# Two-layer GNN kernel: narrower target windows, one-hots built on ScalarE, and source picks compared directly against per-partition node numbers

A Trainium2 kernel in raw Bass, reviewed for correctness before it was run.

## The reference

~~~python
import numpy as np
import jax
import jax.numpy as jnp
def _softmax(x, axis=-1):
    return jax.nn.softmax(x, axis=axis)
def _gelu(x):
    return jax.nn.gelu(x, approximate=True)
def _silu(x):
    return jax.nn.silu(x)
def _sigmoid(x):
    return jax.nn.sigmoid(x)
def _layernorm(x, axis=-1, eps=1e-05):
    m = jnp.mean(x, axis=axis, keepdims=True)
    v = jnp.var(x, axis=axis, keepdims=True)
    return (x - m) / jnp.sqrt(v + eps)
def _scatter_add(tgt, idx, src, axis=0):
    return tgt.at[idx].add(src)
def _segment_sum(src, seg, n):
    return jax.ops.segment_sum(src, seg, n)
kernel_name = 'mk_gnn_preln_d2_gnn_r8_0fe3b5'
def setup_inputs(seed: int=0):
    np.random.seed(seed)
    _w = jnp.asarray
    def _rec_inputs():
        import jax
        import jax.numpy as jnp
        _gk = jax.random.key(seed)
        x = -0.0005121 + 1.001 * jax.random.normal(jax.random.fold_in(_gk, 1), (6250, 64), jnp.float32)
        src = jax.random.randint(jax.random.fold_in(_gk, 2), (200000,), 0, 6250, jnp.int32)
        dst = jnp.minimum((6250 * jax.random.uniform(jax.random.fold_in(_gk, 3), (200000,)) ** 2.0).astype(jnp.int32), 49999)
        _o = jnp.argsort(dst, stable=True)
        src = src[_o]
        dst = dst[_o]
        edge_attr_64 = -2.25437e-05 + 0.999858 * jax.random.normal(jax.random.fold_in(_gk, 12), (200000, 64), jnp.float32)
        edge_weight = jax.random.uniform(jax.random.fold_in(_gk, 13), (200000,), jnp.float32, 0.0, 1)
        return (x, src, dst, edge_attr_64, edge_weight)
    x, src, dst, edge_attr_64, edge_weight = _rec_inputs()
    def _L0_gnn_setup():
        import jax, jax.numpy as jnp
        import numpy as np
        N_NODES = 6250
        N_EDGES = 100000
        D_IN = 64
        D_OUT = 64
        key = jax.random.key(seed)
        k_x, k_src, k_dst, k_w, k_b = jax.random.split(key, 5)
        x = jax.random.normal(k_x, (N_NODES, D_IN), dtype=jnp.float32)
        edge_src = jax.random.randint(k_src, (N_EDGES,), 0, N_NODES, dtype=jnp.int64)
        edge_dst = jax.random.randint(k_dst, (N_EDGES,), 0, N_NODES, dtype=jnp.int64)
        edge_w = jnp.ones((N_EDGES,), dtype=jnp.float32)
        W = jax.random.normal(k_w, (D_IN, D_OUT), dtype=jnp.float32) * (1.0 / np.sqrt(D_IN))
        b = jax.random.normal(k_b, (D_OUT,), dtype=jnp.float32) * 0.01
        return {'x': x, 'edge_src': edge_src, 'edge_dst': edge_dst, 'edge_w': edge_w, 'W': W, 'b': b}
    _L0_gnn_all = _L0_gnn_setup()
    _L0_gnn_in = {k: v for k, v in _L0_gnn_all.items() if k in ('W', 'b')}
    del _L0_gnn_all
    def _L1_gnn_setup():
        import jax, jax.numpy as jnp
        import numpy as np
        N_NODES = 12500
        N_EDGES = 125000
        D_NODE = 64
        D_EDGE = 64
        key = jax.random.key(seed)
        ks = jax.random.split(key, 8)
        node_features = jax.random.normal(ks[0], (N_NODES, D_NODE), dtype=jnp.float32)
        edge_features = jax.random.normal(ks[1], (N_EDGES, D_EDGE), dtype=jnp.float32)
        src = jax.random.randint(ks[2], (N_EDGES,), 0, N_NODES)
        tgt = jax.random.randint(ks[3], (N_EDGES,), 0, N_NODES)
        fan_msg = D_NODE + D_EDGE
        W_msg = jax.random.uniform(ks[4], (fan_msg, D_NODE), dtype=jnp.float32, minval=-1.0 / np.sqrt(fan_msg), maxval=1.0 / np.sqrt(fan_msg))
        b_msg = jnp.zeros((D_NODE,), dtype=jnp.float32)
        W_upd = jax.random.uniform(ks[5], (D_NODE, D_NODE), dtype=jnp.float32, minval=-1.0 / np.sqrt(D_NODE), maxval=1.0 / np.sqrt(D_NODE))
        b_upd = jnp.zeros((D_NODE,), dtype=jnp.float32)
        eps = jnp.zeros((1,), dtype=jnp.float32)
        return {'node_features': node_features, 'edge_features': edge_features, 'W_msg': W_msg, 'b_msg': b_msg, 'W_upd': W_upd, 'b_upd': b_upd, 'eps': eps, 'src': src, 'tgt': tgt}
    _L1_gnn_all = _L1_gnn_setup()
    _L1_gnn_in = {k: v for k, v in _L1_gnn_all.items() if k in ('W_msg', 'b_msg', 'W_upd', 'b_upd', 'eps')}
    del _L1_gnn_all
    return {'x': x, 'src': src, 'dst': dst, 'edge_attr_64': edge_attr_64, 'edge_weight': edge_weight, 'L0_gnn_W': _L0_gnn_in['W'], 'L0_gnn_b': _L0_gnn_in['b'], 'L1_gnn_W_msg': _L1_gnn_in['W_msg'], 'L1_gnn_b_msg': _L1_gnn_in['b_msg'], 'L1_gnn_W_upd': _L1_gnn_in['W_upd'], 'L1_gnn_b_upd': _L1_gnn_in['b_upd'], 'L1_gnn_eps': _L1_gnn_in['eps']}
def reference(x, src, dst, edge_attr_64, edge_weight, L0_gnn_W, L0_gnn_b, L1_gnn_W_msg, L1_gnn_b_msg, L1_gnn_W_upd, L1_gnn_b_upd, L1_gnn_eps):
    import jax
    import jax.numpy as jnp
    def _L0_gnn_ref(x, edge_src, edge_dst, edge_w, W, b):
        import jax, jax.numpy as jnp
        import numpy as np
        N_NODES = 6250
        N_EDGES = 100000
        D_IN = 64
        D_OUT = 64
        h = x @ W + b
        msgs = edge_w[:, None] * h[edge_src]
        agg = jax.ops.segment_sum(msgs, edge_dst, num_segments=N_NODES)
        deg = jax.ops.segment_sum(edge_w, edge_dst, num_segments=N_NODES)
        agg = agg / (deg[:, None] + 1e-06)
        return jax.nn.relu(agg)
    def _L1_gnn_ref(node_features, edge_features, W_msg, b_msg, W_upd, b_upd, eps, src, tgt):
        import jax, jax.numpy as jnp
        import numpy as np
        N_NODES = 12500
        N_EDGES = 125000
        D_NODE = 64
        D_EDGE = 64
        src_feats = node_features[src]
        msg_in = jnp.concatenate([src_feats, edge_features], axis=-1)
        messages = jax.nn.gelu(msg_in @ W_msg + b_msg)
        agg = jax.ops.segment_sum(messages, tgt, num_segments=node_features.shape[0])
        h = (1.0 + eps) * node_features + agg
        out = jax.nn.gelu(h @ W_upd + b_upd)
        return out
    h = jnp.maximum(_layernorm(x, axis=-1), 0.0)
    x = x + _L0_gnn_ref(h, src, dst, edge_weight, L0_gnn_W, L0_gnn_b)
    h = jnp.maximum(_layernorm(x, axis=-1), 0.0)
    x = x + _L1_gnn_ref(h, edge_attr_64, L1_gnn_W_msg, L1_gnn_b_msg, L1_gnn_W_upd, L1_gnn_b_upd, L1_gnn_eps, src, dst)
    return x
_drawn_inputs = setup_inputs
def setup_inputs(seed=0):
    import zlib
    import numpy as np
    out = dict(_drawn_inputs(seed))
    spreads = {'L1_gnn_b_msg': (0.0, 0.1), 'L1_gnn_b_upd': (0.0, 0.382)}
    factors = {'edge_weight': 3.58, 'L0_gnn_b': 8.0}
    for name, (base, spread) in spreads.items():
        noise = np.random.default_rng([zlib.crc32(name.encode()), seed]).standard_normal(out[name].shape)
        drawn = base * np.exp(spread * noise) if base else spread * noise
        out[name] = jnp.asarray(drawn.astype(out[name].dtype))
    for name, factor in factors.items():
        out[name] = (out[name] * factor).astype(out[name].dtype)
    return out
~~~

## The kernel before

This version passed the check below.

Parts that the change does not touch are left out, as marked.

~~~python
import concourse.bass as bass
from concourse import mybir
from contextlib import ExitStack
def two_layer_gnn(
    nc: bass.Bass,
    x: bass.AP,
    src: bass.AP,
    dst: bass.AP,
    edge_attr: bass.AP,
    edge_weight: bass.AP,
    W0: bass.AP,
    b0: bass.AP,
    W_msg: bass.AP,
    b_msg: bass.AP,
    W_upd: bass.AP,
    b_upd: bass.AP,
    eps: bass.AP,
    out: bass.AP,
):
    fp32 = mybir.dt.float32
    i32 = mybir.dt.int32
    u16 = mybir.dt.uint16
# ... lines 23 to 25 left out
    ALU = mybir.AluOpType
    ACT = mybir.ActivationFunctionType
    AX = mybir.AxisListType
    N, D = x.shape
    E = src.shape[0]
    P = 128
    PN = 125
    KN = 5
    CHUNK = PN * KN
    NC = N // CHUNK
    assert NC * CHUNK == N
    J = 8
    G = P * J
    SLOTS = 4
    NG = -(-E // G)
    NG = -(-NG // SLOTS) * SLOTS
    BODIES = NG // SLOTS
    LAST = NG - 1
    assert (NG - 1) * G < E <= NG * G
    TWICE = NG * G - E
    assert TWICE % J == 0
    WIN = 128
    MAXW = -(-N // WIN)
    DA = D + 1
    HALF = (P, NG - P)
    LN_EPS = 1e-5
    DEG_EPS = 1e-6
    NK = NC * KN
    JG = J - 1
    EXTRA = 2
    JP = [[JG - (layer == 0 and s == EXTRA) for s in range(SLOTS)] for layer in range(2)]
    SPLIT = 3
    PAIRS = NG // 2
    PE2 = 2 * P
    PE3 = 3 * P
    h0_table = nc.dram_tensor("h0_table", (N, D), fp32, kind="Internal").ap()
    p1_table = nc.dram_tensor("p1_table", (N, D), fp32, kind="Internal").ap()
    last_src = nc.dram_tensor("last_src", (2, NG, P), u16, kind="Internal").ap()
    x_view = x.rearrange("(c p k) d -> p c (k d)", p=PN, k=KN)
    out_view = out.rearrange("(c p k) d -> p c (k d)", p=PN, k=KN)
    h0_view = h0_table.rearrange("(c p k) d -> p c (k d)", p=PN, k=KN)
    p1_view = p1_table.rearrange("(c p k) d -> p c (k d)", p=PN, k=KN)
    UC = 2
    UNITS = NC // UC
    UN = UC * KN
    UQ = UN // 2
    UD = UN * D
    BANK = 512
    assert UC * UNITS == NC and UQ == 5
    CONSTS = 7
    ctx = ExitStack()
    with ctx:
        def sb(name, shape, dt=fp32):
            return ctx.enter_context(nc.sbuf_tensor(name, shape, dt))
        def sem(name):
            return ctx.enter_context(nc.semaphore(name))
        ident = sb("ident", [P, P])
        iota = sb("iota", [P, WIN])
        ones_row = sb("ones_row", [1, P])
        W0_sb = sb("W0_sb", [DA, DA])
        W1a_sb = sb("W1a_sb", [P, P])
        bm_bc = sb("bm_bc", [PN, D])
        W1b_sb = sb("W1b_sb", [P, P])
        Wu_sb = sb("Wu_sb", [DA, D])
        eps_sb = sb("eps_sb", [P, 1])
        scale1 = sb("scale1", [P, 1])
        node_k = sb("node_k", [PN, KN, PE3], i16)
        parts = sb("parts", [PN, NK, SPLIT * D], bf16)
        src_bc = sb("src_bc", [PN, 2, PE3], u16)
        src_off = sb("src_off", [PN, KN, PE3 + 16], i16)
        pick_all = sb("pick_all", [P, NK * (PE3 + PE2)], bf16)
        pick = [[pick_all[:, 0:NK * w].rearrange("p (n e) -> p n e", n=NK),
                 pick_all[:, NK * PE3:NK * (PE3 + PE2)].rearrange("p (n e) -> p n e", n=NK)] for w in (PE3, PE2)]
        flat_f = pick_all[:, :].bitcast(fp32)
        flat_i = pick_all[:, :].bitcast(i32)
        def prep(flat, n):
            return flat[:, n * 2 * G:(n + 1) * 2 * G].rearrange("p (h e) -> p h e", h=2)
        iota_i = flat_i[:, 10 * G:10 * G + WIN]
        node_i = flat_i[0:PN, 10 * G + WIN:10 * G + WIN + KN]
        src_raw, dst_raw = prep(flat_i, 0), prep(flat_i, 1)
        src_f, dst_f, w_raw = prep(flat_f, 2), prep(flat_f, 3), prep(flat_f, 4)
        src_last = sb("src_last", [P, 2, 2, P], u16)
        src_tab = sb("src_tab", [P, NG * J], u16)
        dw_tab = sb("dw_tab", [P, NG, 2, J])
        stat = sb("stat", [P, 2, 4])
        stat_i = sb("stat_i", [P, 2, 1], i32)
        row_f = sb("row_f", [1, 3, NG])
        minus_row = sb("minus_row", [1, NG])
        row_i = sb("row_i", [1, NG, 4], i32)
        base_bc = sb("base_bc", [P, NG])
        x_sb = sb("x_sb", [PN, NC, KN * D])
        h_sb = sb("h_sb", [PN, NC, KN * D])
        sq = sb("sq", [PN, 2, UC, KN * D])
        ln_m = sb("ln_m", [PN, 4, NK])
        ln_eps = sb("ln_eps", [PN, 1])
# ... lines 121 to 134 left out
        ps = ctx.enter_context(nc.psum_tensor("ps", [P, 8, 512], fp32))
# ... lines 136 to 176 left out
        s_seed = sem("sums_seeded")
        s_scale = sem("scale_ready")
        s_ones = sem("sums_row_of_ones")
        s_last = sem("last_sources_ready")
        s_lastw = sem("last_sources_written")
        s_bc = [[sem(f"src_broadcast{n}_{i}") for i in range(2)] for n in range(2)]
        s_off = [sem("src_offset0_ready"), sem("src_offset1_ready")]
        s_pick = [sem("pick0_ready"), sem("pick1_ready")]
        s_picked = [sem("picked0"), sem("picked1")]
        s_prow = [sem("picked_rows0_ready"), sem("picked_rows1_ready")]
        s_half = sem("pick0_half_ready")
        s_xused = sem("extra_half_picked")
        s_xpicked = sem("extra_picked")
# ... lines 190 to 194 left out
        s_tab = sem("table1_multiplied")
        s_tabc = sem("table1_copied")
        s_idx = [sem(f"idx_ready{s}") for s in range(SLOTS)]
        s_gat = [sem(f"gathered{s}") for s in range(SLOTS)]
        s_ea = [sem(f"edge_attr_loaded{s}") for s in range(SLOTS)]
        s_dw = [sem("dw0_ready"), sem("dw1_ready")]
        s_oh = [sem("onehot0_ready"), sem("onehot1_ready")]
        s_win = [sem("window0_summed"), sem("window1_summed")]
        s_acc = [sem("window0_added"), sem("window1_added")]
        s_more_dw = [sem("more_dw0_ready"), sem("more_dw1_ready")]
        s_more_oh = [sem("more_onehot0_ready"), sem("more_onehot1_ready")]
        s_more_win = [sem("more_window0_summed"), sem("more_window1_summed")]
        s_more_acc = [sem("more_window0_added"), sem("more_window1_added")]
        s_done = sem("group1_summed")
        s_passed = sem("waits_passed")
        s_et = sem("edge_attr_transposed")
# ... lines 211 to 229 left out
        def _(sp):
# ... lines 231 to 236 left out
            def load_edges(to, a, loaded):
                sp.dma_start(to[:, 0, :], a[0:P * G].rearrange("(r e) -> r e", e=G)).then_inc(loaded, 16)
                sp.dma_start(to[0:HALF[1] - 1, 1, :],
                             a[P * G:LAST * G].rearrange("(r e) -> r e", e=G)).then_inc(loaded, 16)
                sp.dma_start(to[HALF[1] - 1:HALF[1], 1, :],
                             a[E - G:E].rearrange("(r e) -> r e", e=G)).then_inc(loaded, 16)
            load_edges(src_raw, src, s_src)
            load_edges(dst_raw, dst, s_dst)
            load_edges(w_raw, edge_weight, s_wt)
            def load_bc(layer, q, i):
                v = last_src[1].rearrange("g e -> (g e)")[bass.ds(q * PE2, PE2)].rearrange("(a n) -> a n", a=1)
                sp.dma_start(src_bc[:, i, 0:PE2], v.to_broadcast([PN, PE2])).then_inc(s_bc[layer][i], 16)
                if layer == 0 and i == 0:
                    v = last_src[0].rearrange("g e -> (g e)")[bass.ds((q + EXTRA // 2) * PE2, P)].rearrange(
                        "(a n) -> a n", a=1)
                    sp.dma_start(src_bc[:, i, PE2:PE3], v.to_broadcast([PN, P])).then_inc(s_bc[layer][i], 16)
            for u in range(UNITS):
                sp.wait_ge(s_h[0], u + 1)
                sp.dma_start(unit(h0_view, u), unit(h_sb, u)).then_inc(s_tabw[0], 16)
            sp.wait_ge(s_last, 1)
            sp.dma_start(last_src[:, 0:P, :].rearrange("t g e -> g t e"), src_last[:, 0, :, :]).then_inc(s_lastw, 16)
            sp.dma_start(last_src[:, P:NG, :].rearrange("t g e -> g t e"),
                         src_last[0:HALF[1], 1, :, :]).then_inc(s_lastw, 16)
            sp.wait_ge(s_lastw, 32)
            for i in range(2):
                load_bc(0, i, i)
            sp.wait_ge(s_const, CONSTS)
            sp.dma_start(W0_sb[0:D, 0:D], W0).then_inc(s_w, 16)
            sp.dma_start(W0_sb[D:DA, 0:D], b0.rearrange("(a n) -> a n", a=1)).then_inc(s_w, 16)
            sp.dma_start(bm_bc[:, :], b_msg.rearrange("(a n) -> a n", a=1).to_broadcast([PN, D])).then_inc(s_w, 16)
            for h in range(2):
                sp.dma_start(W1a_sb[h * D:(h + 1) * D, h * D:(h + 1) * D], W_msg[0:D, :]).then_inc(s_w, 16)
                sp.dma_start(W1b_sb[h * D:(h + 1) * D, h * D:(h + 1) * D], W_msg[D:2 * D, :]).then_inc(s_w, 16)
            sp.dma_start(Wu_sb[0:D, :], W_upd).then_inc(s_w, 16)
            sp.dma_start(Wu_sb[D:DA, :], b_upd.rearrange("(a n) -> a n", a=1)).then_inc(s_w, 16)
            sp.dma_start(eps_sb[:, :], eps.rearrange("(a n) -> a n", a=1).to_broadcast([P, 1])).then_inc(s_w, 16)
            def load_ea(g, s):
                at = E - G if isinstance(g, int) and g == LAST else g * G
# ... lines 275 to 306 left out
            for c in range(0, NC, 2):
                sp.wait_ge(s_fin, c + 2)
                sp.dma_start(out_view[:, c:c + 2, :], h_sb[:, c:c + 2, :]).then_inc(s_out, 16)
            sp.wait_ge(s_out, NC // 2 * 16)
        @block.gpsimd
        def _(pool):
            nc.gpsimd.memset(ident[:, :], 0.0).then_inc(s_identf, 1)
            pool.wait_ge(s_identf, 1)
            nc.gpsimd.affine_select(out=ident[:, :], in_=ident[:, :], compare_op=ALU.not_equal, fill=1.0,
                                    base=0, pattern=[[-1, P]], channel_multiplier=1).then_inc(s_const, 1)
            nc.gpsimd.iota(iota_i[:, :], pattern=[[1, WIN]], base=0, channel_multiplier=0).then_inc(s_const, 1)
            nc.gpsimd.memset(rows[:, :, :, D:DA], 1.0).then_inc(s_const, 1)
            nc.gpsimd.iota(node_i[:, :], pattern=[[1, KN]], base=0,
                           channel_multiplier=KN).then_inc(s_const, 1)
            nc.gpsimd.memset(sums_sb[:, :], 0.0).then_inc(s_zero, 1)
            pool.wait_ge(s_src, 48)
            nc.gpsimd.tensor_copy(src_f[:, 0, :], src_raw[:, 0, :])
            nc.gpsimd.tensor_copy(src_f[0:HALF[1], 1, :], src_raw[0:HALF[1], 1, :]).then_inc(s_srcf, 1)
            pool.wait_ge(s_dst, 48)
            nc.gpsimd.tensor_copy(dst_f[:, 0, :], dst_raw[:, 0, :])
            nc.gpsimd.tensor_copy(dst_f[0:HALF[1], 1, :], dst_raw[0:HALF[1], 1, :]).then_inc(s_dstf, 1)
            for layer, table in ((0, h0_table), (1, p1_table)):
                if layer == 1:
                    pool.wait_ge(s_agg, UNITS)
                    nc.gpsimd.memset(sums_sb[D:DA, :], 1.0).then_inc(s_ones, 1)
                pool.wait_ge(s_tabw[layer], UNITS * 16)
                with pool.Fori(layer * BODIES + 1, (layer + 1) * BODIES + 1) as turn:
                    for s in range(SLOTS):
                        pool.wait_ge(s_const, CONSTS)
                        pool.wait_ge(s_idx[s], turn)
                        pool.wait_ge(s_used[s], turn)
                        for j in range(JP[layer][s]):
                            nc.gpsimd.indirect_dma_start(
# ... lines 340 to 343 left out
        def _(act):
            def copy_dw(layer, g, slot):
                nc.scalar.copy(dw[:, slot, :, :].rearrange("p q j -> p (q j)"),
                               dw_tab[:, bass.ds(g, 1), :, :].rearrange("p a q j -> p (a q j)")).then_inc(s_dw[layer], 1)
            def copy_idx(g, s):
                nc.scalar.copy(idx[:, s, :], src_tab[:, bass.ds(g * J, J)]).then_inc(s_idx[s], 1)
            def square(layer, u):
                act.wait_ge(s_sub[layer], u + 1)
                if u >= 2:
                    act.wait_ge(s_var[layer], u - 1)
                nc.scalar.activation(sq[:, u % 2, :, :], unit(h_sb, u), ACT.Square).then_inc(s_sq[layer], 1)
            def root(layer, u):
                at = slice(u * UN, (u + 1) * UN)
                act.wait_ge(s_var[layer], u + 1)
                nc.scalar.activation(ln_m[:, 2, at], ln_m[:, 1, at], ACT.Sqrt, bias=ln_eps[:, 0:1],
                                     scale=1.0 / D).then_inc(s_std[layer], 1)
            def high(layer, u):
                nc.scalar.copy(split_to(u)[:, :, 0:D], rows3(unit(h_sb, u))).then_inc(s_hi[layer], 1)
            def middle(layer, u):
                act.wait_ge(s_rest[layer], u + 1)
                nc.scalar.copy(split_to(u)[:, :, D:2 * D], rows3(sq[:, u % 2, :, :])).then_inc(s_mid[layer], 1)
            def take(first, to, done):
                for half in range(2):
                    r = HALF[half]
                    act.wait_ge(s_tr, first + half + 1)
                    for m in range(2):
                        last = nc.scalar.copy(
                            to[:, 4 * m:4 * m + 4, half * P:half * P + r],
                            psR[half][:, m, :].rearrange("p (j g) -> p j g", g=P)[:, :, 0:r])
                    last.then_inc(done, 1)
            for u in range(UNITS + 1):
                if u < UNITS:
                    square(0, u)
                if u:
                    root(0, u - 1)
            act.wait_ge(s_src, 48)
            nc.scalar.copy(src_last[:, 0, :, :], src_raw[:, 0, :].rearrange("r (p j) -> r j p", j=J)[:, JG - 1:J, :])
            nc.scalar.copy(src_last[0:HALF[1], 1, :, :],
                           src_raw[0:HALF[1], 1, :].rearrange("r (p j) -> r j p", j=J)[:, JG - 1:J, :]).then_inc(s_last, 1)
            take(0, src_tab[:, :].rearrange("p (g j) -> p j g", j=J), s_srct)
            act.wait_ge(s_srct, 2)
            for s in range(SLOTS):
                copy_idx(s, s)
            act.wait_ge(s_h[0], UNITS)
            for u in range(UNITS):
                high(0, u)
            take(2, dw_tab[:, :, 0, :].rearrange("p g j -> p j g"), s_dwt)
            for u in range(UNITS):
                middle(0, u)
            take(4, dw_tab[:, :, 1, :].rearrange("p g j -> p j g"), s_dwt)
            act.wait_ge(s_tables, 1)
            act.wait_ge(s_dwt, 4)
            for s in range(2):
                copy_dw(0, s, s)
            def first(b, last_body):
                for s in range(SLOTS):
                    g = b * SLOTS + s
                    act.wait_ge(s_gat[s], (b + 1) * (16 * JP[0][s]))
                    if last_body:
                        copy_idx(s, s)
                    else:
                        copy_idx((b + 1) * SLOTS + s, s)
                    act.wait_ge(s_done, g + 1)
                    if last_body and s >= 2:
                        copy_dw(1, s - 2, s - 2)
                    else:
                        copy_dw(0, g + 2, (s + 2) % SLOTS)
                    act.wait_ge(s_dw[0], g + 1)
                    act.wait_ge(s_prow[0], g + 2)
                    if s == EXTRA:
                        act.wait_ge(s_xrow, b + 1)
                    for j in range(J):
                        last = nc.scalar.activation(wrows[:, s % 2, j, :], rows[:, s, j, :], ACT.Copy,
# ... lines 417 to 420 left out
            first(BODIES - 1, True)
            act.wait_ge(s_scale, 1)
            for u in range(UNITS + 2):
                if u >= 2:
                    v = u - 2
                    act.wait_ge(s_ht, v + 1)
                    if v >= 2:
                        act.wait_ge(s_tab, v - 1)
                    nc.scalar.copy(hT[:, v % 2, 0:4 * PN], psH[:, 0, 0:4 * PN])
                    nc.scalar.copy(hT[:, v % 2, 4 * PN:5 * PN], psH[:, 1, 0:PN]).then_inc(s_htc, 1)
                if u < UNITS:
                    square(1, u)
                if 1 <= u <= UNITS:
                    root(1, u - 1)
                if u >= 2:
                    act.wait_ge(s_htc, v + 1)
                    for n in range(UN):
                        last = nc.scalar.activation(
                            nodes_of(v * UN + n), hT[n % 2 * D:(n % 2 + 1) * D, v % 2, n // 2 * PN:(n // 2 + 1) * PN],
                            ACT.Copy, scale=scale1[n % 2 * D:(n % 2 + 1) * D, 0:1])
                    last.then_inc(s_seed, 1)
            act.wait_ge(s_picked[0], NG)
            for u in range(UNITS):
                act.wait_ge(s_tabc, u + 1)
                high(1, u)
                if u:
                    middle(1, u - 1)
            middle(1, UNITS - 1)
            def message(b, s):
                act.wait_ge(s_et, b * SLOTS + (s + 1))
                nc.scalar.copy(eT[:, :], psT[:, :]).then_inc(s_etc, 1)
                act.wait_ge(s_used[s], b + (1 + BODIES + 1))
                act.wait_ge(s_done, b * SLOTS + (NG + s + 1))
                nc.scalar.activation(msg[:, s % 2, :], pre[:, s % 2, :], ACT.Gelu_apprx_tanh).then_inc(s_msg, 1)
            with act.Fori(0, BODIES - 1) as b:
                for s in range(SLOTS):
                    message(b, s)
                    copy_dw(1, b * SLOTS + (s + 2), (s + 2) % SLOTS)
# ... lines 459 to 463 left out
            for c in range(NC):
                act.wait_ge(s_fin_mm, c + 1)
                nc.scalar.activation(h_sb[:, c, :], psN[c % 2][0:PN, 0:KN * D], ACT.Gelu_apprx_tanh).then_inc(s_fin_g, 1)
        @block.tensor
        def _(pe):
            pe.wait_ge(s_const, CONSTS)
            def turn(a, half, to):
                r = HALF[half]
                v = a[0:r, half, :].rearrange("r (p j) -> r j p", j=J)
# ... lines 473 to 495 left out
            for half in range(2):
                pe.wait_ge(s_dwt, half + 1)
                turn(w_raw, half, psR[half])
            def gather(layer, b, s, shift):
                g = b * SLOTS + (s + shift)
                pair = 2 * b + (s + shift) // 2
# ... lines 502 to 509 left out
            def extra(q):
# ... lines 511 to 513 left out
                return last
            def next_extra(b, s, last_body):
                if s == 0:
                    extra(2)
# ... lines 518 to 523 left out
                elif s == 3 and not last_body:
                    extra(1).then_inc(s_xused, 1)
            def windows(layer, b, s, lhs, width):
                g = b * SLOTS + s
                pe.wait_ge(s_oh[layer], b * SLOTS + (s + 1))
                pe.wait_ge(s_acc[layer], b * SLOTS + (s + 1))
                def product(done):
# ... lines 531 to 546 left out
            pe.wait_ge(s_tables, 1)
            def first(b, last_body):
                for s in range(SLOTS):
                    if not (last_body and s == SLOTS - 1):
# ... lines 551 to 556 left out
            first(BODIES - 1, True)
            pe.wait_ge(s_done, NG + 2)
            pe.wait_ge(s_acc[0], NG + 2)
            pe.wait_ge(s_w, 16 * 10)
            def sums_product(sums, c, W, width, to):
                v = sums[:, c * CHUNK:(c + 1) * CHUNK].rearrange("f (p k) -> f k p", k=KN)
                for k in range(KN):
# ... lines 564 to 566 left out
            for u in range(UNITS + 2):
# ... lines 568 to 573 left out
                if u >= 2:
# ... lines 575 to 590 left out
                    last.then_inc(s_tab, 1)
            def edge_transpose(b, s, shift):
                slot = (s + shift) % SLOTS
                g = b * SLOTS + (s + shift)
                pe.wait_ge(s_ea[slot], (b + (s + shift) // SLOTS + 1) * 16)
                if shift:
                    pe.wait_ge(s_etc, g)
# ... lines 598 to 600 left out
                last.then_inc(s_et, 1)
            def edge_product(b, s, shift):
                g = b * SLOTS + (s + shift)
                pe.wait_ge(s_etc, g + 1)
# ... lines 605 to 614 left out
            edge_product(0, 0, 0)
            def second(b, last_body):
                for s in range(SLOTS):
                    if not (last_body and s == SLOTS - 1):
# ... lines 619 to 625 left out
            second(BODIES - 1, True)
            pe.wait_ge(s_done, 2 * NG + 2)
            pe.wait_ge(s_ones, 1)
            pe.wait_ge(s_acc[1], NG + 2)
# ... lines 630 to 634 left out
        def _(dve):
            at = [0, 0]
            def meta(ins):
                at[0] += 1
                ins.then_inc(s_dvm, 1)
# ... lines 640 to 662 left out
            def normed(layer, u):
                dve.wait_ge(s_std[layer], u + 1)
                step(nc.vector.reciprocal(m(3, u), m(2, u)))
                nc.vector.scalar_tensor_tensor(out=rows3(unit(h_sb, u)), in0=rows3(unit(h_sb, u)), scalar=0.0,
                                               in1=mb(3, u), op0=ALU.max, op1=ALU.mult).then_inc(s_h[layer], 1)
            def rest(layer, u):
                dve.wait_ge(s_hi[layer], u + 1)
                if u >= 2:
                    dve.wait_ge(s_parts[layer], u - 1)
                nc.vector.tensor_tensor(rows3(sq[:, u % 2, :, :]), rows3(unit(h_sb, u)), split_to(u)[:, :, 0:D],
                                        ALU.subtract).then_inc(s_rest[layer], 1)
            def low(layer, u):
                dve.wait_ge(s_mid[layer], u + 1)
                nc.vector.tensor_tensor(split_to(u)[:, :, 2 * D:3 * D], rows3(sq[:, u % 2, :, :]),
                                        split_to(u)[:, :, D:2 * D], ALU.subtract).then_inc(s_parts[layer], 1)
            for u in range(UNITS + 2):
                if u < UNITS:
                    dve.wait_ge(s_x[u], 16)
                    centre(0, u)
                if u >= 2:
                    normed(0, u - 2)
                if 1 <= u <= UNITS:
                    variance(0, u - 1)
            dve.wait_ge(s_const, CONSTS)
            meta(nc.vector.tensor_copy(iota[:, :], iota_i[:, :]))
            meta(nc.vector.tensor_copy(node_k[:, :, :], node_i[:, :].unsqueeze(2).to_broadcast([PN, KN, PE3])))
            meta(nc.vector.memset(minus_row[:, :], -1.0))
            dve.wait_ge(s_dstf, 1)
            for half in range(2):
                r = HALF[half]
                nc.vector.tensor_reduce(stat[0:r, half, 0:1], dst_f[0:r, half, :], AX.X, ALU.min)
                meta(nc.vector.tensor_reduce(stat[0:r, half, 1:2], dst_f[0:r, half, :], AX.X, ALU.max))
                meta(nc.vector.tensor_tensor(stat[0:r, half, 2:3], stat[0:r, half, 1:2], stat[0:r, half, 0:1],
                                             ALU.subtract))
                meta(nc.vector.tensor_copy(stat_i[0:r, half, :], stat[0:r, half, 2:3]))
                meta(nc.vector.tensor_scalar(stat_i[0:r, half, :], stat_i[0:r, half, :], 7, None,
                                             ALU.logical_shift_right))
                last = nc.vector.tensor_scalar_add(stat[0:r, half, 3:4], stat_i[0:r, half, :], 1.0)
            last.then_inc(s_stats, 1)
            dve.wait_ge(s_stat_t, 1)
            meta(nc.vector.tensor_copy(row_f[:, 0:2, :],
                                       psS[0:1, :].rearrange("a (q g) -> a q g", q=2)[:, :, 0:NG]))
            nc.vector.tensor_tensor_scan(row_f[:, 2, :], row_f[:, 1, :], minus_row[:, :], 0.0,
                                         ALU.add, ALU.add).then_inc(s_rowf, 1)
            dve.wait_ge(s_rowf, 1)
            meta(nc.vector.scalar_tensor_tensor(out=row_f[:, 2, :], in0=row_f[:, 2, :], scalar=1.0,
                                                in1=row_f[:, 1, :], op0=ALU.add, op1=ALU.subtract))
            meta(nc.vector.tensor_copy(row_i[:, :, 0:3].rearrange("a g q -> a q g"), row_f[:, :, :]))
            rest(0, 0)
            rest(0, 1)
            dve.wait_ge(s_base_ps, 1)
            meta(nc.vector.tensor_copy(base_bc[:, :], psS[:, 0:NG]))
            dve.wait_ge(s_dwt, 2)
            meta(nc.vector.tensor_tensor(dw_tab[:, :, 0, :], dw_tab[:, :, 0, :],
                                         base_bc[:, :].unsqueeze(2).to_broadcast([P, NG, J]), ALU.subtract))
            nc.vector.memset(dw_tab[0:TWICE // J, LAST, 0, :], -1e6).then_inc(s_tables, 1)
            def onehots(slot, done):
                nc.vector.tensor_tensor(onehot[:, slot % 2, :, :], iota[:, :].unsqueeze(1).to_broadcast([P, J, WIN]),
                                        dw[:, slot, 0, :].unsqueeze(2).to_broadcast([P, J, WIN]),
                                        ALU.is_equal).then_inc(done, 1)
            def first_onehots(layer, b, s, shift):
                dve.wait_ge(s_dw[layer], b * SLOTS + (s + shift + 1))
                onehots((s + shift) % SLOTS, s_oh[layer])
            def width(layer, i):
                return PE3 if layer == 0 and i == 0 else PE2
            def offsets(layer, i, turn, q):
                w = width(layer, i)
                dve.wait_ge(s_bc[layer][i], turn * (32 if w == PE3 else 16))
                nc.vector.tensor_tensor(src_off[:, :, 0:w], src_bc[:, i, 0:w].unsqueeze(1).to_broadcast([PN, KN, w]),
                                        node_k[:, :, 0:w], ALU.subtract).then_inc(s_off[layer], 1)
                dve.wait_ge(s_off[layer], q + 1)
            def pick_half(layer, i, half):
                w = width(layer, i)
                for c in range(half * NC // 2, (half + 1) * NC // 2):
                    last = nc.vector.tensor_scalar(pick[layer][i][0:PN, c * KN:(c + 1) * KN, :], src_off[:, :, 0:w],
                                                   float(c * CHUNK), None, ALU.is_equal)
                if half == 1:
                    last.then_inc(s_pick[layer], 1)
                return last
            def next_pick(layer, b, s):
                if s % 2:
                    dve.wait_ge(s_picked[layer], b * SLOTS + (s + 1))
                    dve.wait_ge(s_pick[layer], 2 * b + (s + 3) // 2)
                    if layer == 0 and s == 1:
                        dve.wait_ge(s_xused, b + 1)
                    offsets(layer, (s + 3) // 2 % 2, b + ((s + 3) // 4 + 1), 2 * b + (s + 3) // 2)
                    last = pick_half(layer, (s + 3) // 2 % 2, 0)
                    if layer == 0 and s == 1:
                        last.then_inc(s_half, 1)
                else:
                    pick_half(layer, (s // 2 + 1) % 2, 1)
            def second_pick(layer):
                dve.wait_ge(s_pick[layer], 1)
                offsets(layer, 1, 1, 1)
                pick_half(layer, 1, 0)
            def picked_rows(layer, b, s, shift):
                slot = (s + shift) % SLOTS
                dve.wait_ge(s_picked[layer], b * SLOTS + (s + shift + 1))
                nc.vector.tensor_reduce(rows[:, slot, JG, 0:D], psG[slot % 2].rearrange("p (q d) -> p d q", q=SPLIT),
                                        AX.X, ALU.add).then_inc(s_prow[layer], 1)
            def extra_rows(b):
                dve.wait_ge(s_xpicked, b + 1)
                nc.vector.tensor_reduce(rows[:, EXTRA, JG - 1, 0:D], psX.rearrange("p (q d) -> p d q", q=SPLIT),
                                        AX.X, ALU.add).then_inc(s_xrow, 1)
            def windows_of(b, s):
# ... lines 768 to 770 left out
                return base, count
            def sums(layer, b, s, width, base, count):
                g = b * SLOTS + s
                par = s % 2
                dve.wait_ge(s_win[layer], b * SLOTS + (s + 1))
                dve.wait_ge(s_acc[layer], b * SLOTS + (s + 2))
                to = sums_sb[0:width, bass.ds(base, WIN)]
                nc.vector.tensor_tensor(to, to, psW[par][0:width, :], ALU.add).then_inc(s_acc[layer], 1)
                with dve.If(count > 1):
                    before = dve.value_load(row_i[0:1, bass.ds(g, 1), 2], min_val=0, max_val=MAXW * NG)
                    dve.wait_ge(s_acc[layer], b * SLOTS + (s + 3))
                    dve.sem_inc(s_passed, 1)
                    with dve.Fori(0, count - 1) as i:
                        k = before + i + 1
                        nc.vector.tensor_scalar_add(dw[:, s, 0, :], dw[:, s, 0, :],
                                                    -float(WIN)).then_inc(s_more_dw[layer], 1)
                        dve.wait_ge(s_more_dw[layer], k)
                        onehots(s, s_more_oh[layer])
                        dve.wait_ge(s_more_win[layer], k)
                        at_node = nc.s_assert_within(base + i * WIN + WIN, 0, N - 1, skip_runtime_bounds_check_because=(
                            "a group has just enough windows to reach its greatest target, which is below N"))
                        to = sums_sb[0:width, bass.ds(at_node, WIN)]
                        nc.vector.tensor_tensor(to, to, psW[par][0:width, :], ALU.add).then_inc(s_more_acc[layer], 1)
                        dve.wait_ge(s_more_acc[layer], k)
                nc.vector.memset(tick[:, s:s + 1], 0.0).then_inc(s_done, 1)
            for u in range(UNITS):
                low(0, u)
                if u + 2 < UNITS:
                    rest(0, u + 2)
            dve.wait_ge(s_tr, 6)
            offsets(0, 0, 1, 0)
            pick_half(0, 0, 0)
            pick_half(0, 0, 1)
            dve.wait_ge(s_zero, 1)
            first_onehots(0, 0, 0, 0)
            second_pick(0)
            picked_rows(0, 0, 0, 0)
            def first(b, last_body):
                for s in range(SLOTS):
                    if not (last_body and s == SLOTS - 1):
                        first_onehots(0, b, s, 1)
                    if not last_body or s == 0:
                        next_pick(0, b, s)
                    base, count = windows_of(b, s)
                    if not (last_body and s == SLOTS - 1):
                        picked_rows(0, b, s, 1)
                        if s == 1:
                            extra_rows(b)
                    if last_body and s == 1:
                        dve.wait_ge(s_picked[0], NG - 2)
                        dve.wait_ge(s_pick[0], PAIRS)
                        offsets(1, 0, 1, 0)
                        pick_half(1, 0, 0)
                    elif last_body and s == 2:
                        pick_half(1, 0, 1)
                    elif last_body and s == 3:
                        dve.wait_ge(s_picked[0], NG)
                        second_pick(1)
                    sums(0, b, s, DA, base, count)
            with dve.Fori(0, BODIES - 1) as b:
                first(b, False)
# ... lines 832 to 868 left out
            for u in range(UNITS):
                if u + 1 < UNITS:
                    rest(1, u + 1)
                low(1, u)
            def message_sum(b, s, shift):
                slot = (s + shift) % SLOTS
                g = b * SLOTS + (s + shift)
                dve.wait_ge(s_em, g + 1)
                dve.wait_ge(s_gat[slot], BODIES * 16 * JP[0][slot] + (b + (s + shift) // SLOTS + 1) * (16 * JG))
                dve.wait_ge(s_prow[1], g + 2)
                dve.wait_ge(s_msg, g + 1)
                nc.vector.tensor_tensor(pre[:, slot % 2, :].rearrange("p (j d) -> p j d", d=D),
                                        psM.rearrange("p (j d) -> p j d", d=D), rows[:, slot, :, 0:D],
                                        ALU.add).then_inc(s_used[slot], 1)
            first_onehots(1, 0, 0, 0)
            picked_rows(1, 0, 0, 0)
            message_sum(0, 0, 0)
            def second(b, last_body):
                for s in range(SLOTS):
                    if not (last_body and s == SLOTS - 1):
                        first_onehots(1, b, s, 1)
                    if not last_body or s == 0:
                        next_pick(1, b, s)
                    base, count = windows_of(b, s)
                    if not (last_body and s == SLOTS - 1):
                        picked_rows(1, b, s, 1)
                        message_sum(b, s, 1)
                    sums(1, b, s, D, base, count)
            with dve.Fori(0, BODIES - 1) as b:
                second(b, False)
# ... lines 899 to 902 left out
_INS = ["x", "src", "dst", "edge_attr_64", "edge_weight", "L0_gnn_W", "L0_gnn_b", "L1_gnn_W_msg",
        "L1_gnn_b_msg", "L1_gnn_W_upd", "L1_gnn_b_upd", "L1_gnn_eps"]
_OUTS = [((6250, 64), "float32")]
def kernel(**inputs):
# ... lines 907 to 912 left out
    for name in _INS:
        a = _np.ascontiguousarray(inputs[name])
        arrays[f"in_{name}_dram"] = a
        args.append(nc.dram_tensor(f"in_{name}_dram", a.shape, _mybir.dt.from_np(a.dtype), kind="ExternalInput").ap())
    for i, (shape, dtype) in enumerate(_OUTS):
        dt = _mybir.dt.from_np(_np.dtype(dtype))
        args.append(nc.dram_tensor(f"out_{i}_dram", shape, dt, kind="ExternalOutput").ap())
# ... lines 920 to 924 left out
~~~

## The change

The change takes work off VectorE. The target window shrinks from 128 to 72 nodes, which still holds the span of a sorted 1024-edge group, and ScalarE builds each group's first one-hot as relu(1 - |dw - iota|). GpSimd writes the five shifted source lists `src - k` once. They are broadcast into `src_bc`, and each pick compares them with a per-partition scalar from `node_f`, so the per-pair subtraction and its `src_off` buffer go away.

~~~diff
--- before.py
+++ after.py
@@ -43,9 +43,9 @@
     LAST = NG - 1
     assert (NG - 1) * G < E <= NG * G
     TWICE = NG * G - E
     assert TWICE % J == 0
-    WIN = 128
+    WIN = 72
     MAXW = -(-N // WIN)
     DA = D + 1
     HALF = (P, NG - P)
     LN_EPS = 1e-5
@@ -59,9 +59,9 @@
     PE2 = 2 * P
     PE3 = 3 * P
     h0_table = nc.dram_tensor("h0_table", (N, D), fp32, kind="Internal").ap()
     p1_table = nc.dram_tensor("p1_table", (N, D), fp32, kind="Internal").ap()
-    last_src = nc.dram_tensor("last_src", (2, NG, P), u16, kind="Internal").ap()
+    last_src = nc.dram_tensor("last_src", (2, KN, NG, P), i16, kind="Internal").ap()
     x_view = x.rearrange("(c p k) d -> p c (k d)", p=PN, k=KN)
     out_view = out.rearrange("(c p k) d -> p c (k d)", p=PN, k=KN)
     h0_view = h0_table.rearrange("(c p k) d -> p c (k d)", p=PN, k=KN)
     p1_view = p1_table.rearrange("(c p k) d -> p c (k d)", p=PN, k=KN)
@@ -88,24 +88,24 @@
         W1b_sb = sb("W1b_sb", [P, P])
         Wu_sb = sb("Wu_sb", [DA, D])
         eps_sb = sb("eps_sb", [P, 1])
         scale1 = sb("scale1", [P, 1])
-        node_k = sb("node_k", [PN, KN, PE3], i16)
+        node_f = sb("node_f", [PN, NC])
         parts = sb("parts", [PN, NK, SPLIT * D], bf16)
-        src_bc = sb("src_bc", [PN, 2, PE3], u16)
-        src_off = sb("src_off", [PN, KN, PE3 + 16], i16)
+        src_bc = sb("src_bc", [PN, 2, KN, PE3 + 16], i16)
         pick_all = sb("pick_all", [P, NK * (PE3 + PE2)], bf16)
         pick = [[pick_all[:, 0:NK * w].rearrange("p (n e) -> p n e", n=NK),
                  pick_all[:, NK * PE3:NK * (PE3 + PE2)].rearrange("p (n e) -> p n e", n=NK)] for w in (PE3, PE2)]
         flat_f = pick_all[:, :].bitcast(fp32)
         flat_i = pick_all[:, :].bitcast(i32)
         def prep(flat, n):
             return flat[:, n * 2 * G:(n + 1) * 2 * G].rearrange("p (h e) -> p h e", h=2)
         iota_i = flat_i[:, 10 * G:10 * G + WIN]
-        node_i = flat_i[0:PN, 10 * G + WIN:10 * G + WIN + KN]
+        node_i = flat_i[0:PN, 10 * G + P:10 * G + P + NC]
+        src_last = pick_all[:, 20 * G + 4 * P:20 * G + 4 * P + 4 * KN * P].bitcast(i16).rearrange(
+            "p (h t k e) -> p h t k e", h=2, t=2, k=KN)
         src_raw, dst_raw = prep(flat_i, 0), prep(flat_i, 1)
         src_f, dst_f, w_raw = prep(flat_f, 2), prep(flat_f, 3), prep(flat_f, 4)
-        src_last = sb("src_last", [P, 2, 2, P], u16)
         src_tab = sb("src_tab", [P, NG * J], u16)
         dw_tab = sb("dw_tab", [P, NG, 2, J])
         stat = sb("stat", [P, 2, 4])
         stat_i = sb("stat_i", [P, 2, 1], i32)
@@ -179,9 +179,8 @@
         s_ones = sem("sums_row_of_ones")
         s_last = sem("last_sources_ready")
         s_lastw = sem("last_sources_written")
         s_bc = [[sem(f"src_broadcast{n}_{i}") for i in range(2)] for n in range(2)]
-        s_off = [sem("src_offset0_ready"), sem("src_offset1_ready")]
         s_pick = [sem("pick0_ready"), sem("pick1_ready")]
         s_picked = [sem("picked0"), sem("picked1")]
         s_prow = [sem("picked_rows0_ready"), sem("picked_rows1_ready")]
         s_half = sem("pick0_half_ready")
@@ -197,8 +196,9 @@
         s_idx = [sem(f"idx_ready{s}") for s in range(SLOTS)]
         s_gat = [sem(f"gathered{s}") for s in range(SLOTS)]
         s_ea = [sem(f"edge_attr_loaded{s}") for s in range(SLOTS)]
         s_dw = [sem("dw0_ready"), sem("dw1_ready")]
+        s_dist = [sem("distance0_ready"), sem("distance1_ready")]
         s_oh = [sem("onehot0_ready"), sem("onehot1_ready")]
         s_win = [sem("window0_summed"), sem("window1_summed")]
         s_acc = [sem("window0_added"), sem("window1_added")]
         s_more_dw = [sem("more_dw0_ready"), sem("more_dw1_ready")]
@@ -243,22 +243,25 @@
             load_edges(src_raw, src, s_src)
             load_edges(dst_raw, dst, s_dst)
             load_edges(w_raw, edge_weight, s_wt)
             def load_bc(layer, q, i):
-                v = last_src[1].rearrange("g e -> (g e)")[bass.ds(q * PE2, PE2)].rearrange("(a n) -> a n", a=1)
-                sp.dma_start(src_bc[:, i, 0:PE2], v.to_broadcast([PN, PE2])).then_inc(s_bc[layer][i], 16)
+                v = last_src[1].rearrange("k g e -> k (g e)")[:, bass.ds(q * PE2, PE2)].rearrange(
+                    "(a k) n -> a k n", a=1)
+                sp.dma_start(src_bc[:, i, :, 0:PE2], v.to_broadcast([PN, KN, PE2])).then_inc(s_bc[layer][i], 16)
                 if layer == 0 and i == 0:
-                    v = last_src[0].rearrange("g e -> (g e)")[bass.ds((q + EXTRA // 2) * PE2, P)].rearrange(
-                        "(a n) -> a n", a=1)
-                    sp.dma_start(src_bc[:, i, PE2:PE3], v.to_broadcast([PN, P])).then_inc(s_bc[layer][i], 16)
+                    v = last_src[0].rearrange("k g e -> k (g e)")[:, bass.ds((q + EXTRA // 2) * PE2, P)].rearrange(
+                        "(a k) n -> a k n", a=1)
+                    sp.dma_start(src_bc[:, i, :, PE2:PE3], v.to_broadcast([PN, KN, P])).then_inc(s_bc[layer][i], 16)
             for u in range(UNITS):
                 sp.wait_ge(s_h[0], u + 1)
                 sp.dma_start(unit(h0_view, u), unit(h_sb, u)).then_inc(s_tabw[0], 16)
             sp.wait_ge(s_last, 1)
-            sp.dma_start(last_src[:, 0:P, :].rearrange("t g e -> g t e"), src_last[:, 0, :, :]).then_inc(s_lastw, 16)
-            sp.dma_start(last_src[:, P:NG, :].rearrange("t g e -> g t e"),
-                         src_last[0:HALF[1], 1, :, :]).then_inc(s_lastw, 16)
-            sp.wait_ge(s_lastw, 32)
+            for t in range(2):
+                sp.dma_start(last_src[t, :, 0:P, :].rearrange("k g e -> g k e"),
+                             src_last[:, 0, t, :, :]).then_inc(s_lastw, 16)
+                sp.dma_start(last_src[t, :, P:NG, :].rearrange("k g e -> g k e"),
+                             src_last[0:HALF[1], 1, t, :, :]).then_inc(s_lastw, 16)
+            sp.wait_ge(s_lastw, 64)
             for i in range(2):
                 load_bc(0, i, i)
             sp.wait_ge(s_const, CONSTS)
             sp.dma_start(W0_sb[0:D, 0:D], W0).then_inc(s_w, 16)
@@ -315,17 +318,23 @@
             nc.gpsimd.affine_select(out=ident[:, :], in_=ident[:, :], compare_op=ALU.not_equal, fill=1.0,
                                     base=0, pattern=[[-1, P]], channel_multiplier=1).then_inc(s_const, 1)
             nc.gpsimd.iota(iota_i[:, :], pattern=[[1, WIN]], base=0, channel_multiplier=0).then_inc(s_const, 1)
             nc.gpsimd.memset(rows[:, :, :, D:DA], 1.0).then_inc(s_const, 1)
-            nc.gpsimd.iota(node_i[:, :], pattern=[[1, KN]], base=0,
+            nc.gpsimd.iota(node_i[:, :], pattern=[[CHUNK, NC]], base=0,
                            channel_multiplier=KN).then_inc(s_const, 1)
             nc.gpsimd.memset(sums_sb[:, :], 0.0).then_inc(s_zero, 1)
             pool.wait_ge(s_src, 48)
             nc.gpsimd.tensor_copy(src_f[:, 0, :], src_raw[:, 0, :])
             nc.gpsimd.tensor_copy(src_f[0:HALF[1], 1, :], src_raw[0:HALF[1], 1, :]).then_inc(s_srcf, 1)
             pool.wait_ge(s_dst, 48)
             nc.gpsimd.tensor_copy(dst_f[:, 0, :], dst_raw[:, 0, :])
             nc.gpsimd.tensor_copy(dst_f[0:HALF[1], 1, :], dst_raw[0:HALF[1], 1, :]).then_inc(s_dstf, 1)
+            for half in range(2):
+                r = HALF[half]
+                v = src_raw[0:r, half, :].rearrange("r (p j) -> r j p", j=J)[:, JG - 1:J, :]
+                for k in range(KN):
+                    last = nc.gpsimd.tensor_scalar(src_last[0:r, half, :, k, :], v, float(k), None, ALU.subtract)
+            last.then_inc(s_last, 1)
             for layer, table in ((0, h0_table), (1, p1_table)):
                 if layer == 1:
                     pool.wait_ge(s_agg, UNITS)
                     nc.gpsimd.memset(sums_sb[D:DA, :], 1.0).then_inc(s_ones, 1)
@@ -376,11 +385,8 @@
                     square(0, u)
                 if u:
                     root(0, u - 1)
             act.wait_ge(s_src, 48)
-            nc.scalar.copy(src_last[:, 0, :, :], src_raw[:, 0, :].rearrange("r (p j) -> r j p", j=J)[:, JG - 1:J, :])
-            nc.scalar.copy(src_last[0:HALF[1], 1, :, :],
-                           src_raw[0:HALF[1], 1, :].rearrange("r (p j) -> r j p", j=J)[:, JG - 1:J, :]).then_inc(s_last, 1)
             take(0, src_tab[:, :].rearrange("p (g j) -> p j g", j=J), s_srct)
             act.wait_ge(s_srct, 2)
             for s in range(SLOTS):
                 copy_idx(s, s)
@@ -394,11 +400,23 @@
             act.wait_ge(s_tables, 1)
             act.wait_ge(s_dwt, 4)
             for s in range(2):
                 copy_dw(0, s, s)
+            def hot(layer, b, s):
+                act.wait_ge(s_dw[layer], b * SLOTS + (s + 1))
+                act.wait_ge(s_done, b * SLOTS + (layer * NG + s + 1))
+                for j in range(J):
+                    last = nc.scalar.activation(onehot[:, s % 2, j, :], iota[:, :], ACT.Abs, scale=-1.0,
+                                                bias=dw[:, s, 0, j:j + 1])
+                last.then_inc(s_dist[layer], 1)
+                act.wait_ge(s_dist[layer], b * SLOTS + (s + 1))
+                nc.scalar.activation(onehot[:, s % 2, :, :], onehot[:, s % 2, :, :], ACT.Relu, scale=-1.0,
+                                     bias=1.0).then_inc(s_oh[layer], 1)
+            act.wait_ge(s_zero, 1)
             def first(b, last_body):
                 for s in range(SLOTS):
                     g = b * SLOTS + s
+                    hot(0, b, s)
                     act.wait_ge(s_gat[s], (b + 1) * (16 * JP[0][s]))
                     if last_body:
                         copy_idx(s, s)
                     else:
@@ -448,8 +466,9 @@
             middle(1, UNITS - 1)
             def message(b, s):
                 act.wait_ge(s_et, b * SLOTS + (s + 1))
                 nc.scalar.copy(eT[:, :], psT[:, :]).then_inc(s_etc, 1)
+                hot(1, b, s)
                 act.wait_ge(s_used[s], b + (1 + BODIES + 1))
                 act.wait_ge(s_done, b * SLOTS + (NG + s + 1))
                 nc.scalar.activation(msg[:, s % 2, :], pre[:, s % 2, :], ACT.Gelu_apprx_tanh).then_inc(s_msg, 1)
             with act.Fori(0, BODIES - 1) as b:
@@ -684,9 +703,9 @@
                 if 1 <= u <= UNITS:
                     variance(0, u - 1)
             dve.wait_ge(s_const, CONSTS)
             meta(nc.vector.tensor_copy(iota[:, :], iota_i[:, :]))
-            meta(nc.vector.tensor_copy(node_k[:, :, :], node_i[:, :].unsqueeze(2).to_broadcast([PN, KN, PE3])))
+            meta(nc.vector.tensor_copy(node_f[:, :], node_i[:, :]))
             meta(nc.vector.memset(minus_row[:, :], -1.0))
             dve.wait_ge(s_dstf, 1)
             for half in range(2):
                 r = HALF[half]
@@ -694,9 +713,12 @@
                 meta(nc.vector.tensor_reduce(stat[0:r, half, 1:2], dst_f[0:r, half, :], AX.X, ALU.max))
                 meta(nc.vector.tensor_tensor(stat[0:r, half, 2:3], stat[0:r, half, 1:2], stat[0:r, half, 0:1],
                                              ALU.subtract))
                 meta(nc.vector.tensor_copy(stat_i[0:r, half, :], stat[0:r, half, 2:3]))
-                meta(nc.vector.tensor_scalar(stat_i[0:r, half, :], stat_i[0:r, half, :], 7, None,
+                meta(nc.vector.tensor_scalar(stat_i[0:r, half, :], stat_i[0:r, half, :], 3, None,
+                                             ALU.logical_shift_right))
+                meta(nc.vector.tensor_scalar(stat_i[0:r, half, :], stat_i[0:r, half, :], 911, None, ALU.mult))
+                meta(nc.vector.tensor_scalar(stat_i[0:r, half, :], stat_i[0:r, half, :], 13, None,
                                              ALU.logical_shift_right))
                 last = nc.vector.tensor_scalar_add(stat[0:r, half, 3:4], stat_i[0:r, half, :], 1.0)
             last.then_inc(s_stats, 1)
             dve.wait_ge(s_stat_t, 1)
@@ -719,24 +741,17 @@
             def onehots(slot, done):
                 nc.vector.tensor_tensor(onehot[:, slot % 2, :, :], iota[:, :].unsqueeze(1).to_broadcast([P, J, WIN]),
                                         dw[:, slot, 0, :].unsqueeze(2).to_broadcast([P, J, WIN]),
                                         ALU.is_equal).then_inc(done, 1)
-            def first_onehots(layer, b, s, shift):
-                dve.wait_ge(s_dw[layer], b * SLOTS + (s + shift + 1))
-                onehots((s + shift) % SLOTS, s_oh[layer])
             def width(layer, i):
                 return PE3 if layer == 0 and i == 0 else PE2
-            def offsets(layer, i, turn, q):
-                w = width(layer, i)
-                dve.wait_ge(s_bc[layer][i], turn * (32 if w == PE3 else 16))
-                nc.vector.tensor_tensor(src_off[:, :, 0:w], src_bc[:, i, 0:w].unsqueeze(1).to_broadcast([PN, KN, w]),
-                                        node_k[:, :, 0:w], ALU.subtract).then_inc(s_off[layer], 1)
-                dve.wait_ge(s_off[layer], q + 1)
+            def sources(layer, i, turn):
+                dve.wait_ge(s_bc[layer][i], turn * (32 if width(layer, i) == PE3 else 16))
             def pick_half(layer, i, half):
                 w = width(layer, i)
                 for c in range(half * NC // 2, (half + 1) * NC // 2):
-                    last = nc.vector.tensor_scalar(pick[layer][i][0:PN, c * KN:(c + 1) * KN, :], src_off[:, :, 0:w],
-                                                   float(c * CHUNK), None, ALU.is_equal)
+                    last = nc.vector.tensor_scalar(pick[layer][i][0:PN, c * KN:(c + 1) * KN, :], src_bc[:, i, :, 0:w],
+                                                   node_f[:, c:c + 1], None, ALU.is_equal)
                 if half == 1:
                     last.then_inc(s_pick[layer], 1)
                 return last
             def next_pick(layer, b, s):
@@ -744,17 +759,17 @@
                     dve.wait_ge(s_picked[layer], b * SLOTS + (s + 1))
                     dve.wait_ge(s_pick[layer], 2 * b + (s + 3) // 2)
                     if layer == 0 and s == 1:
                         dve.wait_ge(s_xused, b + 1)
-                    offsets(layer, (s + 3) // 2 % 2, b + ((s + 3) // 4 + 1), 2 * b + (s + 3) // 2)
+                    sources(layer, (s + 3) // 2 % 2, b + ((s + 3) // 4 + 1))
                     last = pick_half(layer, (s + 3) // 2 % 2, 0)
                     if layer == 0 and s == 1:
                         last.then_inc(s_half, 1)
                 else:
                     pick_half(layer, (s // 2 + 1) % 2, 1)
             def second_pick(layer):
                 dve.wait_ge(s_pick[layer], 1)
-                offsets(layer, 1, 1, 1)
+                sources(layer, 1, 1)
                 pick_half(layer, 1, 0)
             def picked_rows(layer, b, s, shift):
                 slot = (s + shift) % SLOTS
                 dve.wait_ge(s_picked[layer], b * SLOTS + (s + shift + 1))
@@ -797,19 +812,16 @@
                 low(0, u)
                 if u + 2 < UNITS:
                     rest(0, u + 2)
             dve.wait_ge(s_tr, 6)
-            offsets(0, 0, 1, 0)
+            sources(0, 0, 1)
             pick_half(0, 0, 0)
             pick_half(0, 0, 1)
             dve.wait_ge(s_zero, 1)
-            first_onehots(0, 0, 0, 0)
             second_pick(0)
             picked_rows(0, 0, 0, 0)
             def first(b, last_body):
                 for s in range(SLOTS):
-                    if not (last_body and s == SLOTS - 1):
-                        first_onehots(0, b, s, 1)
                     if not last_body or s == 0:
                         next_pick(0, b, s)
                     base, count = windows_of(b, s)
                     if not (last_body and s == SLOTS - 1):
@@ -818,9 +830,9 @@
                             extra_rows(b)
                     if last_body and s == 1:
                         dve.wait_ge(s_picked[0], NG - 2)
                         dve.wait_ge(s_pick[0], PAIRS)
-                        offsets(1, 0, 1, 0)
+                        sources(1, 0, 1)
                         pick_half(1, 0, 0)
                     elif last_body and s == 2:
                         pick_half(1, 0, 1)
                     elif last_body and s == 3:
@@ -879,15 +891,12 @@
                 dve.wait_ge(s_msg, g + 1)
                 nc.vector.tensor_tensor(pre[:, slot % 2, :].rearrange("p (j d) -> p j d", d=D),
                                         psM.rearrange("p (j d) -> p j d", d=D), rows[:, slot, :, 0:D],
                                         ALU.add).then_inc(s_used[slot], 1)
-            first_onehots(1, 0, 0, 0)
             picked_rows(1, 0, 0, 0)
             message_sum(0, 0, 0)
             def second(b, last_body):
                 for s in range(SLOTS):
-                    if not (last_body and s == SLOTS - 1):
-                        first_onehots(1, b, s, 1)
                     if not last_body or s == 0:
                         next_pick(1, b, s)
                     base, count = windows_of(b, s)
                     if not (last_body and s == SLOTS - 1):
~~~

## The check

The check is the build for the chip, then a run in the instruction-level simulator with its race detector on. The run must end, and the outputs must be finite and agree with the reference within bounds. The ways it can end:

A. it passes
B. a data race: two accesses to the same memory (SBUF, PSUM or DRAM) that nothing orders, a PSUM bank conflict among them
C. a semaphore race: a wait that different increments can meet, or an increment or clear that is not ordered with a wait and can change what the wait sees
D. deadlock or hang: instructions wait on each other for ever, whether the build finds the cycle, the simulator stops, or the run times out
E. NaN or inf turns up in an output or on the way
F. wrong values: finite, but they differ from the reference by more than the check allows
G. a read of memory that was never written or still holds another tile's data, or an access out of bounds
H. the build refuses the kernel: no space, an operand or instruction that the hardware rules do not allow, or a check of the builder such as low-precision accumulation
I. the chip stops the program with an error

## The review, before the run

**Source lists in `pick_all` (shared storage).**
- In bf16 elements, `src_last` covers 20992..23552. `iota_i` starts at 20480, `node_i` ends at 20756, and the raw tables end at 20480. The width is 32000, so nothing overlaps.
- It lies under `pick[0][1]`, which `second_pick(0)` overwrites only after `sources(0, 1, 1)`. That wait follows `s_lastw` 64 (four DMAs of 16), which follows `s_last`.
- GpSimd's last read of `src_raw` sits before `s_last`, so `pick_half(0, 0, ...)` is ordered behind it through `s_bc[0][0]` at 32. PE reads are covered by `s_tr` 6.

**`src_bc` reuse: least trusted place.**
- Both halves of a pick now read `src_bc`, one group apart. The reload must therefore wait for the whole pick, not just the old subtraction.
- The SP loop is not shown. `s_off` was removed without any edit there, so SP does not use it. The likely wait is `s_pick`, which fires on the last compare of half 1 and is sufficient. An earlier event would race.

**One-hot buffers.**
- `hot` for group g waits `s_done` at g+1 (layer 1: NG+g+1). The final `pe.wait_ge(s_done, NG + 2)` implies two initial increments, so groups up to g-2 are finished. That is the previous owner of `onehot[:, g % 2]`, including its extra windows.
- Layer 1, group 0 needs NG+1, which covers layer 0 group 194, the same parity.
- `s_oh` once implied that VectorE had passed `sums(g-2)`. It still does, through `s_done`, so PE keeps that ordering for `psW`.
- Abs to Relu on the same buffer is guarded by `s_dist`, one increment per group.

**`dw`.**
- Two copies precede layer 0 and each group adds one, so `s_dw` reaches g+1 before `hot` needs it.
- VectorE no longer waits on `s_dw`. Its in-place `dw` update comes after `s_win`, which follows `s_oh`, which follows ScalarE's read.
- `iota` reaches ScalarE through `s_tables`.

**Deadlock.**
- In layer 0, `hot(g)` needs group g-2 done. That depends only on ScalarE work for g-2 or earlier, plus picks that do not need `hot(g)`. `copy_idx` for g+4 now waits for that too, but gathers run four groups ahead.
- In layer 1, the eT copy and `s_etc` come before `hot`. The same `s_done` wait already stood before the Gelu.
- `s_last` moved to GpSimd, after `s_src` and `s_dst`. SP issues both loads before waiting on it.

**Window count.**
- (d>>3)*911>>13 equals floor(d/72) while d>>3 is below 1170. The maximum is 781.
- The product is at most 711491. The Trainium skill's VectorE page says integers run through fp32 and are exact below 2^24, so this is safe.
- With dst = 6250u², a group spans about 64 nodes at the top, give or take 2, so nearly every group has one window.

**Values and dtypes.**
- `node_i` is 625c + 5p. The test `src - k == 625c + 5p` matches the `(c p k)` layout. Values -4..6249 fit int16.
- Layout `t` 0 and 1 holds j = 6 and 7, as before. `last_src` slices `[128,5,128]` and `[68,5,128]` match their sources.
- dw - iota is an exact small integer, and the -1e6 rows give relu of a large negative, so zero. Rounding in a narrow `onehot` could not turn a nonzero distance into 0.
- The Trainium skill's page on ScalarE activation LUTs lists abs and relu in every set, so no table switch is added.

**Build.**
- Semaphore count is unchanged: two removed, two added. SBUF use falls.
- Small doubts remain: the immediate `bias=1.0`, the integer immediate 911 with `ALU.mult`, GpSimd int32 to int16 output, and any hidden slice that used 128 in place of `WIN`.

**Uninitialised reads.** The 16-element pad in `src_bc` is never read, and the extra columns are read only when width is PE3, after `s_bc` 32.

Chances: A 0.78, B 0.07, C 0.01, D 0.03, E 0.01, F 0.03, G 0.02, H 0.04, I 0.01.

Forecast: A.

## The result

The version passed the check. It also gave the right result on a Trainium2 chip.

## Why

No earlier try and no run with a part removed is shown. The pass and the chip result are facts. The reasons below come from reading the code, and every slip named is "not run".

**One-hot buffers.** ScalarE now writes `onehot[:, s % 2]`, PE reads it, and VectorE may rewrite it for extra windows. The line `act.wait_ge(s_done, b * SLOTS + (layer * NG + s + 1))` orders them. The end of layer 0 waits `NG + 2`, so two increments are seeds. For group g the wait therefore covers groups up to g-2, the previous user of that half. At layer 1, group 0, it asks for 197 with NG = 196. That means 195 groups done, 0 to 194, and 194 has the right parity. Within layer 0, one count lower would cover only groups up to g-3, and no other wait shown keeps ScalarE off a half that group g-2 may still be using; at layer 1, group 0, ScalarE has also waited on `s_ht`, which PE signals after its own wait for `NG + 2`.

**In-place Relu.** It reads what the Abs instructions wrote on the same engine. `act.wait_ge(s_dist[layer], b * SLOTS + (s + 1))` orders the two, with one increment per group. Without it, program order alone would stand between the write and the read.

**The removed `s_dw` wait on VectorE.** `s_dw` reaches at least g+1 before `hot` for group g, which is what it needs: in layer 0, two initial copies plus one per earlier trip, except that the last two trips of layer 0 copy for layer 1 instead. VectorE touches `dw` only after `s_win`. That comes after PE's wait on `s_oh`, which comes after ScalarE's read. The old wait also preceded `picked_rows`, which writes `rows` slot (g+1) % 4 in trip g. That slot last served group g-3, whose `sums` VectorE has already passed.

**`src_last` inside `pick_all`.** It spans bf16 elements 20992 to 23552, clear of `iota_i` and of `node_i` (20736 to 20756). `pick[0][0]` ends at 19200, so the first pick to overwrite `src_last` is `pick[0][1]` (`pick[1][1]` shares its storage later). That write follows `sources(0, 1, 1)`, whose broadcast SP issues after `sp.wait_ge(s_lastw, 64)`. Four DMAs of 16 make exactly 64. Leaving 32 would have let SP broadcast before all four had landed.

**`src_bc`.** The second half of a pick now reads it a trip after the first half, so the reload must wait for the whole pick. The SP loop is left out and unchanged, and it cannot use `s_off`, which is gone. The clean race detector supports a sufficient wait there; which semaphore it is remains unsettled.

**Values.** `node_f[p, c]` is 625c + 5p, and the test `src - k == 625c + 5p` matches the `(c p k)` layout. Sources run from -4 to 6249, so int16 holds them. An unsigned type could have spoiled the negative ones, for instance by clamping them to node 0. The one-hot relu(1 - |dw - iota|) is 1 at distance 0 and 0 at any other integer. The -1e6 rows give 0.

**Window count.** (d>>3)·911>>13 equals floor(d/72) up to d = 6249, and the product, at most 711491, is exact in fp32.

**What is not settled.** From the dst formula, 1024 edges span about 64 nodes at the top, give or take about 2. A span of 72 or more is then unlikely, and the extra-window loop may have taken no trips. The pass may show only that the count comes out as 1. Keeping the old shift by 7 might have passed too. The hidden declarations, including the dtype of `onehot`, are not shown; the result says only that the kernel works with them.

## On a chip

The Trainium skill's page on DMA says completion is not FIFO per issuing engine and that only the full semaphore count means the data has landed; the visible waits here (64 on `s_lastw`, 32 or 16 per turn on `s_bc`) ask for full counts. The chip gave the right result, but how many runs that rests on is not shown.

## The review in hindsight

The forecast was right. The deciding step was the count on `s_done`: "`hot` for group g waits `s_done` at g+1", read against the two seeds implied by `NG + 2`. The same step showed that PE keeps its old ordering now that VectorE no longer signals `s_oh`. The review also named `src_bc` as the weakest place and inferred from the removal of `s_off` that the hidden SP loop waits on something else.

Two gaps are real but harmless. For the dropped `s_dw` wait it examined only `dw`; that wait also came before `picked_rows` writes `rows`, and the slot's last owner should have been counted. It wrote that "nearly every group has one window" without adding that a pass would then hardly test the new count arithmetic or the extra-window loop.

## What to carry to other kernels

When an instruction moves to another engine, list every order its old waits and signals gave as a side effect, and find for each buffer the wait that now supplies it, with counts. When a staging copy is dropped so that consumers read the loaded buffer directly, the buffer lives longer, and its reload must wait for the last consumer. When a window or tile size changes, follow it into the shift and multiply constants, and ask whether the test data reaches the path they control.
